# A macaron block (top-2 expert FFN, Mamba SSM, expert FFN again) as a raw Bass kernel: five engines software-pipelined over pairs of sequences with hand-counted semaphores

A Trainium2 kernel in raw Bass, reviewed for correctness before it was run.

## The reference

~~~python
import numpy as np
import jax
import jax.numpy as jnp
def _softmax(x, axis=-1):
    return jax.nn.softmax(x, axis=axis)
def _gelu(x):
    return jax.nn.gelu(x, approximate=True)
def _silu(x):
    return jax.nn.silu(x)
def _sigmoid(x):
    return jax.nn.sigmoid(x)
def _layernorm(x, axis=-1, eps=1e-05):
    m = jnp.mean(x, axis=axis, keepdims=True)
    v = jnp.var(x, axis=axis, keepdims=True)
    return (x - m) / jnp.sqrt(v + eps)
def _scatter_add(tgt, idx, src, axis=0):
    return tgt.at[idx].add(src)
def _segment_sum(src, seg, n):
    return jax.ops.segment_sum(src, seg, n)
kernel_name = 'mk_macaron_d1_jaxref_r8_24705e'
def setup_inputs(seed: int=0):
    np.random.seed(seed)
    _w = jnp.asarray
    def _L0_attn_setup():
        import jax, jax.numpy as jnp
        import numpy as np
        D_MODEL = 128
        D_INNER = 256
        D_STATE = 16
        DT_RANK = 64
        D_CONV = 4
        EPS = 1e-05
        B_SZ, L = (2, 256)
        def _silu(x):
            return x * jax.nn.sigmoid(x)
        key = jax.random.key(seed)
        ks = jax.random.split(key, 8)
        s = 0.02
        inp = {'x': jax.random.normal(ks[0], (B_SZ, L, D_MODEL), jnp.float32), 'in_proj_w': jax.random.normal(ks[1], (D_MODEL, 2 * D_INNER), jnp.float32) * s, 'conv_w': jax.random.normal(ks[2], (D_INNER, 1, D_CONV), jnp.float32) * s, 'conv_b': jnp.zeros((D_INNER,), jnp.float32), 'x_proj_w': jax.random.normal(ks[3], (D_INNER, DT_RANK + 2 * D_STATE), jnp.float32) * s, 'dt_proj_w': jax.random.normal(ks[4], (DT_RANK, D_INNER), jnp.float32) * s, 'dt_proj_b': jax.random.normal(ks[5], (D_INNER,), jnp.float32) * s, 'A_log': jnp.log(jnp.broadcast_to(jnp.arange(1, D_STATE + 1, dtype=jnp.float32), (D_INNER, D_STATE))), 'D': jnp.ones((D_INNER,), jnp.float32), 'out_proj_w': jax.random.normal(ks[6], (D_INNER, D_MODEL), jnp.float32) * s, 'norm_w': jnp.ones((D_MODEL,), jnp.float32)}
        return inp
    _L0_attn_in = _L0_attn_setup()
    def _L0_ffn_setup():
        import jax, jax.numpy as jnp
        import numpy as np
        TOP_K = 2
        key = jax.random.key(seed)
        k0, k1, k2, k3 = jax.random.split(key, 4)
        B, T, C, E, F = (4, 256, 128, 8, 512)
        x = jax.random.normal(k0, (B, T, C), dtype=jnp.float32)
        gate_w = jax.random.normal(k1, (C, E), dtype=jnp.float32) * 0.02
        w1 = jax.random.normal(k2, (E, C, F), dtype=jnp.float32) * 0.02
        w2 = jax.random.normal(k3, (E, F, C), dtype=jnp.float32) * 0.02
        return {'x': x, 'gate_w': gate_w, 'w1': w1, 'w2': w2}
    _L0_ffn_in = _L0_ffn_setup()
    _d = {'L0_attn_x': _L0_attn_in['x'], 'L0_attn_in_proj_w': _L0_attn_in['in_proj_w'], 'L0_attn_conv_w': _L0_attn_in['conv_w'], 'L0_attn_conv_b': _L0_attn_in['conv_b'], 'L0_attn_x_proj_w': _L0_attn_in['x_proj_w'], 'L0_attn_dt_proj_w': _L0_attn_in['dt_proj_w'], 'L0_attn_dt_proj_b': _L0_attn_in['dt_proj_b'], 'L0_attn_A_log': _L0_attn_in['A_log'], 'L0_attn_D': _L0_attn_in['D'], 'L0_attn_out_proj_w': _L0_attn_in['out_proj_w'], 'L0_attn_norm_w': _L0_attn_in['norm_w'], 'L0_ffn_gate_w': _L0_ffn_in['gate_w'], 'L0_ffn_w1': _L0_ffn_in['w1'], 'L0_ffn_w2': _L0_ffn_in['w2']}
    _x0 = _d['L0_attn_x']
    _d['L0_attn_x'] = jax.random.normal(jax.random.fold_in(jax.random.key(seed), 1), (16, 256, 128), dtype=_x0.dtype)
    del _x0
    return _d
def reference(L0_attn_x, L0_attn_in_proj_w, L0_attn_conv_w, L0_attn_conv_b, L0_attn_x_proj_w, L0_attn_dt_proj_w, L0_attn_dt_proj_b, L0_attn_A_log, L0_attn_D, L0_attn_out_proj_w, L0_attn_norm_w, L0_ffn_gate_w, L0_ffn_w1, L0_ffn_w2):
    def _L0_attn_ref(x, in_proj_w, conv_w, conv_b, x_proj_w, dt_proj_w, dt_proj_b, A_log, D, out_proj_w, norm_w):
        import jax, jax.numpy as jnp
        import numpy as np
        D_MODEL = 128
        D_INNER = 256
        D_STATE = 16
        DT_RANK = 64
        D_CONV = 4
        EPS = 1e-05
        B_SZ, L = (2, 256)
        def _silu(x):
            return x * jax.nn.sigmoid(x)
        b, l, d = x.shape
        xn = x * jax.lax.rsqrt(jnp.mean(x * x, axis=-1, keepdims=True) + EPS) * norm_w
        x_and_res = xn @ in_proj_w
        xi, res = jnp.split(x_and_res, 2, axis=-1)
        xc = jax.lax.conv_general_dilated(xi.transpose(0, 2, 1), conv_w, window_strides=(1,), padding=[(D_CONV - 1, 0)], feature_group_count=D_INNER, dimension_numbers=('NCH', 'OIH', 'NCH')) + conv_b[None, :, None]
        xi = _silu(xc.transpose(0, 2, 1))
        x_dbl = xi @ x_proj_w
        delta, Bm, Cm = jnp.split(x_dbl, [DT_RANK, DT_RANK + D_STATE], axis=-1)
        delta = jax.nn.softplus(delta @ dt_proj_w + dt_proj_b)
        A = -jnp.exp(A_log)
        deltaA = jnp.exp(delta[..., None] * A)
        deltaB_u = delta[..., None] * Bm[:, :, None, :] * xi[..., None]
        def step(state, inputs):
            dA_t, dBu_t, C_t = inputs
            state = dA_t * state + dBu_t
            y_t = jnp.einsum('bdn,bn->bd', state, C_t)
            return (state, y_t)
        state0 = jnp.zeros((b, D_INNER, D_STATE), xi.dtype)
        _, ys = jax.lax.scan(step, state0, (deltaA.transpose(1, 0, 2, 3), deltaB_u.transpose(1, 0, 2, 3), Cm.transpose(1, 0, 2)))
        y = ys.transpose(1, 0, 2) + xi * D
        y = y * _silu(res)
        out = y @ out_proj_w + x
        return out
    def _L0_ffn_ref(x, gate_w, w1, w2):
        import jax, jax.numpy as jnp
        import numpy as np
        TOP_K = 2
        E = gate_w.shape[-1]
        probs = jax.nn.softmax(x @ gate_w, axis=-1)
        topw, topi = jax.lax.top_k(probs, TOP_K)
        topw = topw / topw.sum(axis=-1, keepdims=True)
        combine = (jax.nn.one_hot(topi, E, dtype=x.dtype) * topw[..., None]).sum(axis=-2)
        def body(acc, params):
            w1_i, w2_i, cw = params
            h = jax.nn.gelu(x @ w1_i, approximate=False)
            return (acc + cw[..., None] * (h @ w2_i), None)
        acc0 = jnp.zeros_like(x)
        out, _ = jax.lax.scan(body, acc0, (w1, w2, jnp.moveaxis(combine, -1, 0)))
        return out
    x = L0_attn_x
    x = x + 0.5 * _L0_ffn_ref(_layernorm(x, axis=-1), L0_ffn_gate_w, L0_ffn_w1, L0_ffn_w2)
    x = x + _L0_attn_ref(_layernorm(x, axis=-1), L0_attn_in_proj_w, L0_attn_conv_w, L0_attn_conv_b, L0_attn_x_proj_w, L0_attn_dt_proj_w, L0_attn_dt_proj_b, L0_attn_A_log, L0_attn_D, L0_attn_out_proj_w, L0_attn_norm_w)
    x = x + 0.5 * _L0_ffn_ref(_layernorm(x, axis=-1), L0_ffn_gate_w, L0_ffn_w1, L0_ffn_w2)
    return x
_drawn_inputs = setup_inputs
def setup_inputs(seed=0):
    import zlib
    import numpy as np
    out = dict(_drawn_inputs(seed))
    spreads = {'L0_attn_conv_b': (0.0, 0.8), 'L0_attn_D': (1.0, 0.6), 'L0_attn_norm_w': (1.0, 0.6)}
    factors = {'L0_attn_in_proj_w': 8.0,
     'L0_attn_conv_w': 8.0,
     'L0_attn_x_proj_w': 8.0,
     'L0_attn_dt_proj_w': 8.0,
     'L0_attn_dt_proj_b': 8.0,
     'L0_attn_A_log': 8.0,
     'L0_attn_out_proj_w': 8.0}
    for name, (base, spread) in spreads.items():
        noise = np.random.default_rng([zlib.crc32(name.encode()), seed]).standard_normal(out[name].shape)
        drawn = base * np.exp(spread * noise) if base else spread * noise
        out[name] = jnp.asarray(drawn.astype(out[name].dtype))
    for name, factor in factors.items():
        out[name] = (out[name] * factor).astype(out[name].dtype)
    return out
~~~

## The kernel

A first version; none has passed the check yet.

The kernel keeps all activations and weights in SBUF and works on pairs of sequences (four 128-token tiles). One trip overlaps the first FFN of pair j, the SSM of pair j-1 and the second FFN of pair j-2; two peeled trips open the pipeline, a `Fori` runs the full trips and two more trips close it. Each trip is divided into slots in which PE, ACT and DVE each do their FFN step and their SSM step, ordered by cumulative semaphore counts that `Stages` computes from j. The SSM recurrence runs as a vector-engine scan over the concatenated state, half and time axes, with B and C broadcast over partitions by bf16 selection matmuls on a three-way split.

~~~python
import concourse.bass as bass
from concourse import mybir
from contextlib import ExitStack
F32 = mybir.dt.float32
BF16 = mybir.dt.bfloat16
I32 = mybir.dt.int32
U32 = mybir.dt.uint32
ALU = mybir.AluOpType
ACT = mybir.ActivationFunctionType
P = 128
BATCH, SEQ, C = 16, 256, 128
E, F = 8, 512
DI, NST, RANK, TAPS = 256, 16, 64, 4
EPS = 1e-5
RSQRT_GUESS = float(0x5F3759DF)
TILES = BATCH * SEQ // P
PAIR_TILES = 4
PAIRS = TILES // PAIR_TILES
SEQ_TILES = SEQ // P
TOK = PAIR_TILES * P
KF = F // P
HALVES = DI // P
XP = RANK + 2 * NST
BC = 2 * NST
UNITS = NST // 2
UNIT = 2 * HALVES * SEQ
FIRST_FULL, END_FULL, LAST = 2, PAIRS, PAIRS + 1
SEQ_START = (0, 14)
TRANSPOSE, CONV, GATE, XPROJ, DTPROJ = range(5)
UNIT0 = 5
SUM_LAG = 2
YFIN = UNIT0 + UNITS + SUM_LAG
OUTP = YFIN + 1
class Stages:
    def __init__(self, j, ffn1, ssm, ffn2):
        self.j, self.ffn1, self.ssm, self.ffn2 = j, ffn1, ssm, ffn2
        self.steps = [(s, e) for e in range(E) for s in ((1, 0) if ffn1 and ffn2 else (0,) if ffn1 else (1,))]
        self.slots = max(2 * len(self.steps) + 3, SEQ_START[1] + OUTP + 1 if ssm else 0)
        self.routes = [s for s in (1, 0) if (ffn2, ffn1)[1 - s]]
        full = not isinstance(j, int)
        self.ffn_before = 16 * j - 16 if full else {0: 0, 1: 8, PAIRS: 16 * PAIRS - 16, LAST: 16 * PAIRS - 8}[j]
        self.routes_before = 2 * j - 2 if full else {0: 0, 1: 1, PAIRS: 2 * PAIRS - 2, LAST: 2 * PAIRS - 1}[j]
        self.seqs_before = 2 * j - 2 if full or j else 0
        uses = 2 * (UNITS + 6)
        self.front_before = 2 * self.routes_before + uses * (j - 1 if full or j else 0)
        order = [(w, "route", s) for s in self.routes for w in ("rows", "logits")]
        if ssm:
            for slot in range(self.slots):
                for q, at in self.seq_tasks(slot):
                    if at in (TRANSPOSE, CONV, GATE, XPROJ, DTPROJ, OUTP) or UNIT0 <= at < UNIT0 + UNITS:
                        order.append((at, "seq", q))
        self.front_at = {use: n for n, use in enumerate(order)}
    def seq_tasks(self, slot):
        if not self.ssm:
            return []
        return [(q, slot - SEQ_START[q]) for q in range(2) if 0 <= slot - SEQ_START[q] <= OUTP]
    def front(self, *use):
        return self.front_before + self.front_at[use]
    def rows(self, stage=None, q=None):
        before = self.routes_before + self.seqs_before
        return before + (self.routes.index(stage) if q is None else len(self.routes) + q)
    def pair(self, stage):
        return self.j - (2 if stage else 0)
def some(count):
    return not isinstance(count, int) or count > 0
def macaron_mamba_moe(nc, x, in_proj_w, conv_w, conv_b, x_proj_w, dt_proj_w, dt_proj_b, A_log, D,
                      out_proj_w, norm_w, gate_w, w1, w2, out):
    ctx = ExitStack()
    with ctx:
        def sb(name, shape, dt=F32):
            return ctx.enter_context(nc.sbuf_tensor(name, shape, dt))
        def ps(name, shape):
            return ctx.enter_context(nc.psum_tensor(name, shape, F32))
        def sem(name):
            return ctx.enter_context(nc.semaphore(name))
        x_rows = x.rearrange("b (s p) c -> p (b s) c", p=P)
        out_rows = out.rearrange("b (s p) c -> p (b s) c", p=P)
        x_all = sb("x_all", [P, TILES, C])
        w1_sb = sb("w1_sb", [P, E, F])
        w2_sb = sb("w2_sb", [P, E, KF, C])
        gate_sb = sb("gate_sb", [P, E])
        inproj_sb = sb("inproj_sb", [P, 2 * DI])
        taps_sb = sb("taps_sb", [P, DI, TAPS])
        normw_sb = sb("normw_sb", [P, 1])
        convw_sb = sb("convw_sb", [P, TAPS, DI])
        resw_sb = sb("resw_sb", [P, DI])
        convb_sb = sb("convb_sb", [P, HALVES])
        dtb_sb = sb("dtb_sb", [P, HALVES])
        d_sb = sb("d_sb", [P, HALVES])
        alog_sb = sb("alog_sb", [P, HALVES, NST])
        a_sb = sb("a_sb", [P, HALVES, NST])
        xproj_sb = sb("xproj_sb", [P, HALVES, XP])
        xbc_sb = sb("xbc_sb", [P, HALVES, 3, BC])
        dtproj_sb = sb("dtproj_sb", [RANK, DI])
        outproj_sb = sb("outproj_sb", [P, HALVES, C])
        ident = sb("ident", [P, P])
        pick = sb("pick", [3 * BC, BC, P], BF16)
        expert_ids = sb("expert_ids", [P, E])
        rows = sb("rows", [P, PAIR_TILES, C])
        stats = sb("stats", [P, PAIR_TILES, 6])
        moments = sb("moments", [P, PAIR_TILES, 2])
        rs_in = sb("rs_in", [P, PAIR_TILES])
        rs_half = sb("rs_half", [P, PAIR_TILES])
        rs_int = sb("rs_int", [P, PAIR_TILES], I32)
        rs_t = sb("rs_t", [P, PAIR_TILES])
        rstd = sb("rstd", [P, PAIR_TILES])
        rstd2 = sb("rstd2", [P, PAIR_TILES])
        rms_in = sb("rms_in", [P, PAIR_TILES])
        lnT = [sb(f"lnT{s}", [P, TOK]) for s in range(2)]
        combine_w = [sb(f"combine_w{s}", [P, PAIR_TILES, E]) for s in range(2)]
        logits = sb("logits", [P, PAIR_TILES, E])
        top = sb("top", [P, PAIR_TILES, 8])
        top_at = sb("top_at", [P, PAIR_TILES, 8], U32)
        top_atf = sb("top_atf", [P, PAIR_TILES, 2])
        top_gap = sb("top_gap", [P, PAIR_TILES])
        top_exp = sb("top_exp", [P, PAIR_TILES])
        top_sum = sb("top_sum", [P, PAIR_TILES])
        top_w = sb("top_w", [P, PAIR_TILES, 2])
        onehot = sb("onehot", [P, 2, PAIR_TILES, E])
        hT = sb("hT", [P, 2, KF, TOK])
        xnT = sb("xnT", [P, TAPS - 1 + SEQ])
        lrow = sb("lrow", [P, SEQ_TILES, C])
        xi = sb("xi", [P, 2, HALVES, SEQ])
        sres = sb("sres", [P, 2, HALVES, SEQ])
        rank_sb = sb("rank_sb", [RANK, SEQ])
        bc_f = sb("bc_f", [3 * BC, SEQ])
        bc_mid = sb("bc_mid", [3 * BC, SEQ], BF16)
        bc3 = sb("bc3", [3 * BC, SEQ], BF16)
        z = sb("z", [P, HALVES, SEQ])
        zneg = sb("zneg", [P, HALVES, SEQ])
        ez = sb("ez", [P, HALVES, SEQ])
        ez1 = sb("ez1", [P, HALVES, SEQ])
        lnz = sb("lnz", [P, HALVES, SEQ])
        delta = sb("delta", [P, HALVES, SEQ])
        udx = sb("udx", [P, HALVES, SEQ])
        NDA = 4
        dA = sb("dA", [P, NDA, 2, HALVES, SEQ])
        dBu = sb("dBu", [P, 2, HALVES, SEQ])
        state = sb("state", [P, 2, 2, HALVES, SEQ])
        cs = sb("cs", [P, 2, 2, SEQ])
        prod = sb("prod", [P, 2, 2, HALVES, SEQ])
        yskip = sb("yskip", [P, HALVES, SEQ])
        yT = sb("yT", [P, HALVES, SEQ])
        hP = ps("hP", [P, 2, 2, TOK])
        oP = ps("oP", [P, PAIR_TILES, C])
        front = ps("front", [P, TOK])
        bP = ps("bP", [P, 2, SEQ])
        yP = ps("yP", [P, HALVES, SEQ])
        x0_in = sem("x0_in")
        x_in = sem("x_in")
        w_in = sem("w_in")
        small_in = sem("small_in")
        ident_ready = sem("ident_ready")
        ident_zero = sem("ident_zero")
        a_exp_ready = sem("a_exp_ready")
        a_ready = sem("a_ready")
        ssm_weights_ready = sem("ssm_weights_ready")
        rows_ready = sem("rows_ready")
        front_full = sem("front_full")
        front_read = sem("front_read")
        gap_ready = sem("gap_ready")
        gap_exp_ready = sem("gap_exp_ready")
        h_full = sem("h_full")
        gelu_done = sem("gelu_done")
        o_full = sem("o_full")
        combined = sem("combined")
        sp_arg = sem("sp_arg")
        sp_act = sem("sp_act")
        delta_ready = sem("delta_ready")
        dA_ready = sem("dA_ready")
        bc3_ready = sem("bc3_ready")
        b_full = sem("b_full")
        b_read = sem("b_read")
        scan_done = sem("scan_done")
        prod_done = sem("prod_done")
        sum_done = sem("sum_done")
        y_ready = sem("y_ready")
        out_done = sem("out_done")
        block = ctx.enter_context(nc.Block())
        SMALL_DMAS = 11
        W_DMAS = 5
        def iterations(eng, body):
            body(Stages(0, True, False, False))
            body(Stages(1, True, True, False))
            with eng.Fori(FIRST_FULL, END_FULL) as j:
                body(Stages(j, True, True, True))
            body(Stages(PAIRS, False, True, True))
            body(Stages(LAST, False, False, True))
        @block.sync
        def _(sp):
            sp.dma_start(x_all[:, 0:PAIR_TILES, :], x_rows[:, 0:PAIR_TILES, :]).then_inc(x0_in, 16)
            sp.dma_start(gate_sb[:, :], gate_w).then_inc(w_in, 16)
            for e in range(0, E, E // 2):
                sp.dma_start(w1_sb[:, e:e + E // 2, :], w1[e:e + E // 2].rearrange("e c f -> c e f")).then_inc(w_in, 16)
                sp.dma_start(w2_sb[:, e:e + E // 2, :, :],
                             w2[e:e + E // 2].rearrange("e (k p) c -> p e k c", p=P)).then_inc(w_in, 16)
            sp.dma_start(x_all[:, PAIR_TILES:, :], x_rows[:, PAIR_TILES:, :]).then_inc(x_in, 16)
            def body(st):
                if st.ffn2:
                    sp.wait_ge(combined, st.ffn_before + len(st.steps))
                    t = st.pair(1) * PAIR_TILES
                    sp.dma_start(out_rows[:, bass.ds(t, PAIR_TILES), :],
                                 x_all[:, bass.ds(t, PAIR_TILES), :]).then_inc(out_done, 16)
            iterations(sp, body)
            sp.wait_ge(out_done, 16 * PAIRS)
        @block.gpsimd
        def _(pool):
            pool.memset(ident[:, :], 0.0).then_inc(ident_zero, 1)
            pool.wait_ge(ident_zero, 1)
            pool.affine_select(out=ident[:, :], in_=ident[:, :], compare_op=ALU.not_equal, fill=1.0,
                               base=0, pattern=[[-1, P]], channel_multiplier=1).then_inc(ident_ready, 1)
            pool.iota(expert_ids[:, :], [[1, E]], base=0, channel_multiplier=0,
                      allow_small_or_imprecise_dtypes=True).then_inc(ident_ready, 1)
            def body(st):
                for slot in range(st.slots):
                    for q, at in st.seq_tasks(slot):
                        if UNIT0 <= at < UNIT0 + UNITS:
                            k = at - UNIT0
                            u = (st.seqs_before + q) * UNITS + k
                            pool.wait_ge(scan_done, u + 1)
                            pool.wait_ge(front_read, st.front(at, "seq", q) + 1)
                            if some(u - 1):
                                pool.wait_ge(sum_done, u - 1)
                            pool.tensor_tensor(prod[:, k % 2], state[:, k % 2],
                                               cs[:, k % 2].unsqueeze(2).broadcast_to([P, 2, HALVES, SEQ]),
                                               ALU.mult).then_inc(prod_done, 1)
            iterations(pool, body)
        @block.scalar
        def _(act):
            act.dma_start(inproj_sb[:, :], in_proj_w).then_inc(small_in, 16)
            act.dma_start(taps_sb[:, :, :], conv_w.rearrange("d o k -> (o d) k").partition_broadcast(P)).then_inc(small_in, 16)
            act.dma_start(normw_sb[:, :], norm_w.rearrange("(p o) -> p o", o=1)).then_inc(small_in, 16)
            with nc.allow_non_contiguous_dma(reason="vectors of 256 over partitions"):
                act.dma_start(convb_sb[:, :], conv_b.rearrange("(h p) -> p h", p=P)).then_inc(small_in, 16)
                act.dma_start(dtb_sb[:, :], dt_proj_b.rearrange("(h p) -> p h", p=P)).then_inc(small_in, 16)
                act.dma_start(d_sb[:, :], D.rearrange("(h p) -> p h", p=P)).then_inc(small_in, 16)
            act.dma_start(alog_sb[:, :, :], A_log.rearrange("(h p) n -> p h n", p=P)).then_inc(small_in, 16)
            act.dma_start(xproj_sb[:, :, :], x_proj_w.rearrange("(h p) n -> p h n", p=P)).then_inc(small_in, 16)
            act.dma_start(dtproj_sb[:, :], dt_proj_w).then_inc(small_in, 16)
            act.dma_start(outproj_sb[:, :, :], out_proj_w.rearrange("(h p) n -> p h n", p=P)).then_inc(small_in, 16)
            act.dma_start(xbc_sb[:, :, 0, :], x_proj_w[:, RANK:XP].rearrange("(h p) n -> p h n", p=P)).then_inc(small_in, 16)
            act.wait_ge(small_in, 16 * SMALL_DMAS)
            act.preload_act_table_set("natural_log_exp_and_others")
            act.activation(a_sb[:, :, :], alog_sb[:, :, :], ACT.Exp).then_inc(a_exp_ready, 1)
            def body(st):
                for r, s in enumerate(st.routes):
                    act.preload_act_table_set("natural_log_exp_and_others")
                    act.wait_ge(gap_ready, st.routes_before + r + 1)
                    act.activation(top_exp[:, :], top_gap[:, :], ACT.Exp).then_inc(gap_exp_ready, 1)
                for slot in range(st.slots):
                    i = slot // 2
                    if slot % 2 == 0 and i < len(st.steps):
                        f = st.ffn_before + i
                        act.preload_act_table_set("gelu_and_others")
                        if some(f - 1):
                            act.wait_ge(o_full, f - 1)
                        for g in range(2):
                            act.wait_ge(h_full, 2 * f + g + 1)
                            act.activation(hT[:, i % 2, 2 * g:2 * g + 2, :], hP[:, g], ACT.Gelu).then_inc(gelu_done, 1)
                    for q, at in st.seq_tasks(slot):
                        m = st.seqs_before + q
                        if at == CONV:
                            act.preload_act_table_set("silu_and_others")
                            act.wait_ge(front_full, st.front(at, "seq", q) + 1)
                            if some(m - 1):
                                act.wait_ge(y_ready, m - 1)
                            for h in range(HALVES):
                                ins = act.activation(xi[:, q, h, :], front[:, h * SEQ:(h + 1) * SEQ], ACT.Silu,
                                                     bias=convb_sb[:, h:h + 1])
                            ins.then_inc(front_read, 1)
                        if at == GATE:
                            act.preload_act_table_set("silu_and_others")
                            act.wait_ge(front_full, st.front(at, "seq", q) + 1)
                            act.activation(sres[:, q, :, :], front[:, :].rearrange("p (h t) -> p h t", h=HALVES),
                                           ACT.Silu).then_inc(front_read, 1)
                        if at == DTPROJ:
                            act.preload_act_table_set("natural_log_exp_and_others")
                            act.wait_ge(sp_arg, 2 * m + 1)
                            act.activation(ez[:, :, :], zneg[:, :, :], ACT.Exp).then_inc(sp_act, 1)
                            act.wait_ge(sp_arg, 2 * m + 2)
                            act.activation(lnz[:, :, :], ez1[:, :, :], ACT.Ln).then_inc(sp_act, 1)
                        if UNIT0 <= at < UNIT0 + UNITS:
                            k = at - UNIT0
                            if k % 2 == 0:
                                act.preload_act_table_set("natural_log_exp_and_others")
                                if k == 0:
                                    act.wait_ge(delta_ready, m + 1)
                                for kk in (k, k + 1):
                                    u = m * UNITS + kk
                                    if some(u - NDA + 1):
                                        act.wait_ge(scan_done, u - NDA + 1)
                                    for n in range(2):
                                        for h in range(HALVES):
                                            ins = act.activation(dA[:, kk % NDA, n, h, 1:SEQ], delta[:, h, 1:SEQ], ACT.Exp,
                                                                 scale=a_sb[:, h, 2 * kk + n:2 * kk + n + 1])
                                    ins.then_inc(dA_ready, 1)
                            u = m * UNITS + k
                            act.wait_ge(front_full, st.front(at, "seq", q) + 1)
                            if some(u - 1):
                                act.wait_ge(prod_done, u - 1)
                            act.activation(cs[:, k % 2], front[:, :].rearrange("p (n t) -> p n t", n=2),
                                           ACT.Copy).then_inc(front_read, 1)
            act.wait_ge(a_ready, 1)
            iterations(act, body)
        @block.vector
        def _(dve):
            def rsqrt(dst, src, eps):
                n = slice(0, src.shape[1])
                dve.tensor_scalar(rs_in[:, n], src, eps, None, ALU.add)
                dve.drain()
                dve.tensor_scalar(rs_int[:, n], rs_in[:, n].bitcast(I32), 1, None, ALU.logical_shift_right)
                dve.tensor_scalar(rs_half[:, n], rs_in[:, n], -0.5, None, ALU.mult)
                dve.drain()
                dve.tensor_scalar(dst.bitcast(I32), rs_int[:, n], -1.0, RSQRT_GUESS, ALU.mult, ALU.add)
                dve.drain()
                for _ in range(3):
                    dve.tensor_tensor(rs_t[:, n], dst, dst, ALU.mult)
                    dve.drain()
                    dve.tensor_tensor(rs_t[:, n], rs_t[:, n], rs_half[:, n], ALU.mult)
                    dve.drain()
                    dve.scalar_tensor_tensor(dst, rs_t[:, n], 1.5, dst, ALU.add, ALU.mult)
                    dve.drain()
            def mean_and_var(t0, n):
                for i in range(n):
                    dve.bn_stats(stats[:, i, :], x_all[:, bass.ds(t0 + i, 1), :].squeeze(1))
                dve.drain()
                for i in range(n):
                    dve.bn_aggr(moments[:, i, :], stats[:, i, :])
                dve.drain()
            dve.wait_ge(small_in, 16 * SMALL_DMAS)
            dve.tensor_scalar(inproj_sb[:, :], inproj_sb[:, :], normw_sb[:, 0:1], None, ALU.mult)
            dve.memset(xnT[:, 0:TAPS - 1], 0.0)
            dve.memset(dA[:, :, :, :, 0:1], 0.0)
            dve.drain()
            for k in range(TAPS):
                dve.tensor_tensor(convw_sb[:, k, :], inproj_sb[:, 0:DI], taps_sb[:, :, k], ALU.mult)
            dve.tensor_copy(resw_sb[:, :], inproj_sb[:, DI:])
            for part in (1, 2):
                dve.tensor_copy(xbc_sb[:, :, part, :], xbc_sb[:, :, 0, :])
            dve.wait_ge(ident_ready, 2)
            for part in range(3):
                r = slice(part * BC, (part + 1) * BC)
                dve.tensor_copy(pick[r], ident[r, r].unsqueeze(2).broadcast_to([BC, BC, P]))
            dve.drain()
            dve.wait_ge(a_exp_ready, 1)
            dve.tensor_scalar(a_sb[:, :, :], a_sb[:, :, :], -1.0, None, ALU.mult).then_inc(a_ready, 1)
            def body(st):
                for n, s in enumerate(st.routes):
                    t0 = st.pair(s) * PAIR_TILES
                    if s == 0 and isinstance(st.j, int):
                        dve.wait_ge(x_in if st.j else x0_in, 16)
                    mean_and_var(t0, PAIR_TILES)
                    rsqrt(rstd[:, :], moments[:, :, 1], EPS)
                    for i in range(PAIR_TILES):
                        ins = dve.tensor_scalar(rows[:, i, :], x_all[:, bass.ds(t0 + i, 1), :].squeeze(1),
                                                moments[:, i, 0:1], rstd[:, i:i + 1], ALU.subtract, ALU.mult)
                    ins.then_inc(rows_ready, 1)
                    dve.wait_ge(front_full, st.front("rows", "route", s) + 1)
                    dve.tensor_copy(lnT[s][:, :], front[:, :]).then_inc(front_read, 1)
                    dve.wait_ge(front_full, st.front("logits", "route", s) + 1)
                    dve.tensor_copy(logits[:, :, :].rearrange("p t e -> p (t e)"),
                                    front[:, 0:PAIR_TILES * E]).then_inc(front_read, 1)
                    dve.drain()
                    for i in range(PAIR_TILES):
                        dve.max(top[:, i, :], logits[:, i, :])
                    dve.drain()
                    dve.tensor_tensor(top_gap[:, :], top[:, :, 1], top[:, :, 0], ALU.subtract).then_inc(gap_ready, 1)
                    for i in range(PAIR_TILES):
                        dve.max_index(top_at[:, i, :], top[:, i, :], logits[:, i, :])
                    dve.drain()
                    dve.tensor_copy(top_atf[:, :, :], top_at[:, :, 0:2])
                    dve.wait_ge(gap_exp_ready, st.routes_before + n + 1)
                    dve.tensor_scalar(top_sum[:, :], top_exp[:, :], 1.0, None, ALU.add)
                    dve.drain()
                    dve.reciprocal(top_sum[:, :], top_sum[:, :])
                    dve.drain()
                    dve.tensor_scalar(top_w[:, :, 0], top_sum[:, :], 0.5, None, ALU.mult)
                    dve.scalar_tensor_tensor(top_w[:, :, 1], top_exp[:, :], 0.5, top_sum[:, :], ALU.mult, ALU.mult)
                    full = [P, PAIR_TILES, E]
                    for k in range(2):
                        dve.tensor_tensor(onehot[:, k], expert_ids[:, :].unsqueeze(1).broadcast_to(full),
                                          top_atf[:, :, k:k + 1].broadcast_to(full), ALU.is_equal)
                    dve.drain()
                    for k in range(2):
                        dve.tensor_tensor(onehot[:, k], onehot[:, k], top_w[:, :, k:k + 1].broadcast_to(full), ALU.mult)
                    dve.drain()
                    dve.tensor_tensor(combine_w[s][:, :, :], onehot[:, 0], onehot[:, 1], ALU.add)
                    dve.drain()
                for slot in range(st.slots):
                    i = slot // 2 - 2
                    if slot % 2 == 0 and 0 <= i < len(st.steps):
                        s, e = st.steps[i]
                        t0 = st.pair(s) * PAIR_TILES
                        dve.wait_ge(o_full, st.ffn_before + i + 1)
                        for t in range(PAIR_TILES):
                            xt = x_all[:, bass.ds(t0 + t, 1), :].squeeze(1)
                            ins = dve.scalar_tensor_tensor(xt, oP[:, t, :], combine_w[s][:, t, e:e + 1], xt,
                                                           ALU.mult, ALU.add)
                        ins.then_inc(combined, 1)
                        dve.drain()
                    for q, at in st.seq_tasks(slot):
                        m = st.seqs_before + q
                        t0 = (st.j - 1) * PAIR_TILES + q * SEQ_TILES
                        xs = x_all[:, bass.ds(t0, SEQ_TILES), :]
                        if at == TRANSPOSE:
                            mean_and_var(t0, SEQ_TILES)
                            rsqrt(rstd[:, 0:SEQ_TILES], moments[:, 0:SEQ_TILES, 1], EPS)
                            dve.tensor_tensor(rms_in[:, 0:SEQ_TILES], rstd[:, 0:SEQ_TILES], rstd[:, 0:SEQ_TILES], ALU.mult)
                            dve.drain()
                            dve.tensor_tensor(rms_in[:, 0:SEQ_TILES], rms_in[:, 0:SEQ_TILES],
                                              moments[:, 0:SEQ_TILES, 1], ALU.mult)
                            dve.drain()
                            rsqrt(rstd2[:, 0:SEQ_TILES], rms_in[:, 0:SEQ_TILES], EPS)
                            for i in range(SEQ_TILES):
                                dve.tensor_scalar(lrow[:, i, :], x_all[:, bass.ds(t0 + i, 1), :].squeeze(1),
                                                  moments[:, i, 0:1], rstd[:, i:i + 1], ALU.subtract, ALU.mult)
                            dve.drain()
                            for i in range(SEQ_TILES):
                                ins = dve.tensor_scalar(rows[:, i, :], lrow[:, i, :], rstd2[:, i:i + 1], None, ALU.mult)
                            ins.then_inc(rows_ready, 1)
                            dve.tensor_tensor(xs, xs, lrow[:, :, :], ALU.add)
                            dve.wait_ge(front_full, st.front(at, "seq", q) + 1)
                            dve.tensor_copy(xnT[:, TAPS - 1:], front[:, 0:SEQ]).then_inc(front_read, 1)
                        if at == XPROJ:
                            dve.wait_ge(front_full, st.front(at, "seq", q) + 1)
                            dve.tensor_copy(rank_sb[:, :], front[0:RANK, 0:SEQ])
                            dve.tensor_copy(bc_f[:, :], front[0:3 * BC, SEQ:2 * SEQ])
                            dve.tensor_copy(bc3[:, :], front[0:3 * BC, SEQ:2 * SEQ]).then_inc(front_read, 1)
                            dve.drain()
                            dve.tensor_tensor(bc_f[:, :], bc_f[:, :], bc3[:, :], ALU.subtract)
                            dve.drain()
                            dve.tensor_copy(bc_mid[:, :], bc_f[:, :])
                            dve.drain()
                            dve.tensor_copy(bc3[BC:2 * BC, :], bc_mid[BC:2 * BC, :])
                            dve.tensor_tensor(bc3[2 * BC:3 * BC, :], bc_f[2 * BC:3 * BC, :], bc_mid[2 * BC:3 * BC, :],
                                              ALU.subtract)
                            dve.drain()
                            dve.sem_inc(bc3_ready, 1)
                        if at == DTPROJ:
                            dve.wait_ge(front_full, st.front(at, "seq", q) + 1)
                            for h in range(HALVES):
                                ins = dve.tensor_scalar(z[:, h, :], front[:, h * SEQ:(h + 1) * SEQ],
                                                        dtb_sb[:, h:h + 1], None, ALU.add)
                            ins.then_inc(front_read, 1)
                            dve.drain()
                            dve.scalar_tensor_tensor(zneg[:, :, :], z[:, :, :], -1.0, z[:, :, :], ALU.mult,
                                                     ALU.min).then_inc(sp_arg, 1)
                            dve.wait_ge(sp_act, 2 * m + 1)
                            dve.tensor_scalar(ez1[:, :, :], ez[:, :, :], 1.0, None, ALU.add).then_inc(sp_arg, 1)
                            dve.drain()
                            dve.scalar_tensor_tensor(ez[:, :, :], ez1[:, :, :], -1.0, ez[:, :, :], ALU.add, ALU.subtract)
                            dve.drain()
                            dve.wait_ge(sp_act, 2 * m + 2)
                            dve.tensor_tensor(lnz[:, :, :], lnz[:, :, :], ez[:, :, :], ALU.subtract)
                            dve.drain()
                            if some(m):
                                dve.wait_ge(dA_ready, m * UNITS)
                            dve.scalar_tensor_tensor(delta[:, :, :], z[:, :, :], 0.0, lnz[:, :, :], ALU.max,
                                                     ALU.add).then_inc(delta_ready, 1)
                            dve.drain()
                            dve.tensor_tensor(udx[:, :, :], delta[:, :, :], xi[:, q, :, :], ALU.mult)
                            dve.drain()
                        if UNIT0 <= at < UNIT0 + UNITS:
                            k = at - UNIT0
                            u = m * UNITS + k
                            shape = [P, 2, HALVES, SEQ]
                            dve.wait_ge(b_full, u + 1)
                            dve.tensor_tensor(dBu[:, :, :, :], udx[:, :, :].unsqueeze(1).broadcast_to(shape),
                                              bP[:, :, :].unsqueeze(2).broadcast_to(shape), ALU.mult).then_inc(b_read, 1)
                            dve.drain()
                            dve.wait_ge(dA_ready, u + 1)
                            if some(u - 1):
                                dve.wait_ge(prod_done, u - 1)
                            dve.tensor_tensor_scan(state[:, k % 2].rearrange("p n h t -> p (n h t)"),
                                                   dA[:, k % NDA].rearrange("p n h t -> p (n h t)"),
                                                   dBu[:, :, :, :].rearrange("p n h t -> p (n h t)"),
                                                   0.0, ALU.mult, ALU.add).then_inc(scan_done, 1)
                            dve.drain()
                        if at == YFIN:
                            dve.wait_ge(sum_done, (m + 1) * UNITS)
                            for h in range(HALVES):
                                dve.scalar_tensor_tensor(yskip[:, h, :], xi[:, q, h, :], d_sb[:, h:h + 1], yP[:, h, :],
                                                         ALU.mult, ALU.add)
                            dve.drain()
                            dve.tensor_tensor(yT[:, :, :], yskip[:, :, :], sres[:, q], ALU.mult).then_inc(y_ready, 1)
                        if at == OUTP:
                            dve.wait_ge(front_full, st.front(at, "seq", q) + 1)
                            dve.tensor_tensor(xs, xs, front[:, 0:SEQ_TILES * C].rearrange("p (t c) -> p t c", c=C),
                                              ALU.add).then_inc(front_read, 1)
                            dve.drain()
            dve.sem_inc(ssm_weights_ready, 1)
            iterations(dve, body)
        @block.tensor
        def _(pe):
            pe.wait_ge(ident_ready, 2)
            def body(st):
                if isinstance(st.j, int) and st.j == 1:
                    pe.wait_ge(ssm_weights_ready, 1)
                for s in st.routes:
                    pe.wait_ge(rows_ready, st.rows(stage=s) + 1)
                    before = st.front("rows", "route", s)
                    if some(before):
                        pe.wait_ge(front_read, before)
                    for t in range(PAIR_TILES):
                        ins = pe.transpose(front[:, t * P:(t + 1) * P], rows[:, t, :], ident[:, :])
                    ins.then_inc(front_full, 1)
                    pe.wait_ge(front_read, before + 1)
                    if isinstance(st.j, int) and st.j == 0:
                        pe.wait_ge(w_in, 16 * W_DMAS)
                    for t in range(PAIR_TILES):
                        ins = pe.matmul(front[:, t * E:(t + 1) * E], lnT[s][:, t * P:(t + 1) * P], gate_sb[:, :],
                                        start=True, stop=True)
                    ins.then_inc(front_full, 1)
                for slot in range(st.slots):
                    i = slot // 2
                    if slot % 2 == 0 and i < len(st.steps):
                        s, e = st.steps[i]
                        f = st.ffn_before + i
                        for g in range(2):
                            if some(2 * f + g - 1):
                                pe.wait_ge(gelu_done, 2 * f + g - 1)
                            for k in range(2):
                                c0 = (2 * g + k) * P
                                ins = pe.matmul(hP[:, g, k, :], w1_sb[:, e, c0:c0 + P], lnT[s][:, :], start=True, stop=True)
                            ins.then_inc(h_full, 1)
                    i = slot // 2 - 1
                    if slot % 2 == 1 and 0 <= i < len(st.steps):
                        s, e = st.steps[i]
                        f = st.ffn_before + i
                        pe.wait_ge(gelu_done, 2 * f + 2)
                        if some(f):
                            pe.wait_ge(combined, f)
                        for t in range(PAIR_TILES):
                            for k in range(KF):
                                ins = pe.matmul(oP[:, t, :], hT[:, i % 2, k, t * P:(t + 1) * P], w2_sb[:, e, k, :],
                                                start=k == 0, stop=k == KF - 1)
                        ins.then_inc(o_full, 1)
                    for q, at in st.seq_tasks(slot):
                        m = st.seqs_before + q
                        if ((at, "seq", q)) in st.front_at:
                            before = st.front(at, "seq", q)
                            if at >= UNIT0 and at < UNIT0 + UNITS:
                                u = m * UNITS + at - UNIT0
                                if at == UNIT0:
                                    pe.wait_ge(bc3_ready, m + 1)
                                if some(u):
                                    pe.wait_ge(b_read, u)
                                for n in range(2):
                                    ins = pe.matmul(bP[:, n, :], pick[:, 2 * (at - UNIT0) + n, :], bc3[:, :],
                                                    start=True, stop=True)
                                ins.then_inc(b_full, 1)
                            if some(before):
                                pe.wait_ge(front_read, before)
                            if at == TRANSPOSE:
                                pe.wait_ge(rows_ready, st.rows(q=q) + 1)
                                for t in range(SEQ_TILES):
                                    ins = pe.transpose(front[:, t * P:(t + 1) * P], rows[:, t, :], ident[:, :])
                            elif at == CONV:
                                for h in range(HALVES):
                                    for k in range(TAPS):
                                        ins = pe.matmul(front[:, h * SEQ:(h + 1) * SEQ], convw_sb[:, k, h * P:(h + 1) * P],
                                                        xnT[:, k:k + SEQ], start=k == 0, stop=k == TAPS - 1)
                            elif at == GATE:
                                for h in range(HALVES):
                                    ins = pe.matmul(front[:, h * SEQ:(h + 1) * SEQ], resw_sb[:, h * P:(h + 1) * P],
                                                    xnT[:, TAPS - 1:], start=True, stop=True)
                            elif at == XPROJ:
                                for h in range(HALVES):
                                    ins = pe.matmul(front[0:RANK, 0:SEQ], xproj_sb[:, h, 0:RANK], xi[:, q, h, :],
                                                    start=h == 0, stop=h == HALVES - 1)
                                for h in range(HALVES):
                                    ins = pe.matmul(front[0:3 * BC, SEQ:2 * SEQ],
                                                    xbc_sb[:, h].rearrange("p r n -> p (r n)"), xi[:, q, h, :],
                                                    start=h == 0, stop=h == HALVES - 1)
                            elif at == DTPROJ:
                                for h in range(HALVES):
                                    ins = pe.matmul(front[:, h * SEQ:(h + 1) * SEQ], dtproj_sb[:, h * P:(h + 1) * P],
                                                    rank_sb[:, :], start=True, stop=True)
                            elif at == OUTP:
                                pe.wait_ge(y_ready, m + 1)
                                for t in range(SEQ_TILES):
                                    for h in range(HALVES):
                                        ins = pe.matmul(front[:, t * C:(t + 1) * C], yT[:, h, t * P:(t + 1) * P],
                                                        outproj_sb[:, h, :], start=h == 0, stop=h == HALVES - 1)
                            else:
                                for n in range(2):
                                    ins = pe.matmul(front[:, n * SEQ:(n + 1) * SEQ], pick[:, NST + 2 * (at - UNIT0) + n, :],
                                                    bc3[:, :], start=True, stop=True)
                            ins.then_inc(front_full, 1)
                        k = at - UNIT0 - SUM_LAG
                        if 0 <= k < UNITS:
                            u = m * UNITS + k
                            if k == 0 and some(m):
                                pe.wait_ge(y_ready, m)
                            pe.wait_ge(prod_done, u + 1)
                            for n in range(2):
                                ins = pe.matmul(yP[:, :, :].rearrange("p h t -> p (h t)"), ident[:, :],
                                                prod[:, k % 2, n].rearrange("p h t -> p (h t)"),
                                                start=k == 0 and n == 0, stop=k == UNITS - 1 and n == 1)
                            ins.then_inc(sum_done, 1)
            iterations(pe, body)
_INS = ["L0_attn_x", "L0_attn_in_proj_w", "L0_attn_conv_w", "L0_attn_conv_b", "L0_attn_x_proj_w",
        "L0_attn_dt_proj_w", "L0_attn_dt_proj_b", "L0_attn_A_log", "L0_attn_D", "L0_attn_out_proj_w",
        "L0_attn_norm_w", "L0_ffn_gate_w", "L0_ffn_w1", "L0_ffn_w2"]
def kernel(**inputs):
    import numpy as _np
    import concourse.bacc as _bacc
    from concourse import mybir as _mybir
    from concourse.bass_utils import run_bass_kernel_spmd as _run
    nc = _bacc.Bacc("TRN2", target_bir_lowering=False, num_devices=1)
    arrays, args = {}, []
    for name in _INS:
        a = _np.ascontiguousarray(inputs[name])
        arrays[f"in_{name}"] = a
        args.append(nc.dram_tensor(f"in_{name}", a.shape, _mybir.dt.from_np(a.dtype), kind="ExternalInput").ap())
    out = nc.dram_tensor("out", (BATCH, SEQ, C), F32, kind="ExternalOutput").ap()
    macaron_mamba_moe(nc, *args, out)
    r = _run(nc, [arrays], core_ids=[0])
    return r.results[0]["out"]
~~~

## The check

The check is the build for the chip, then a run in the instruction-level simulator with its race detector on. The run must end, and the outputs must be finite and agree with the reference within bounds. The ways it can end:

A. it passes
B. a data race: two accesses to the same memory (SBUF, PSUM or DRAM) that nothing orders, a PSUM bank conflict among them
C. a semaphore race: a wait that different increments can meet, or an increment or clear that is not ordered with a wait and can change what the wait sees
D. deadlock or hang: instructions wait on each other for ever, whether the build finds the cycle, the simulator stops, or the run times out
E. NaN or inf turns up in an output or on the way
F. wrong values: finite, but they differ from the reference by more than the check allows
G. a read of memory that was never written or still holds another tile's data, or an access out of bounds
H. the build refuses the kernel: no space, an operand or instruction that the hardware rules do not allow, or a check of the builder such as low-precision accumulation
I. the chip stops the program with an error

## The review, before the run

**Counts over trips.** `ffn_before` is 0, 8, 16j-16, 112, 120, which matches 8, 8, six trips of 16, 8, 8. `routes_before` is 0, 1, 2j-2, 14, 15. One SSM trip uses `front` 2*(8+6)=28 times, and `front_before` follows that. `rows` in the last trip expects 15+16=31 earlier increments, which is right. The DMA totals agree: 11 on `small_in`, 5 on `w_in`, 8 outputs against `16 * PAIRS`. The last combine falls at slot 34 of 35, and the last OUTP at slot 30.

**`front` (one PSUM bank, many users).** PE waits for every earlier read (`pe.wait_ge(front_read, before)`) before each use. Increments from ACT and DVE are therefore serialized through PE, and no count can be met by the wrong reader. Both sides take their order from the same `front_at` list. In slots 14 to 16, where the two sequences overlap, q0 comes before q1 on every engine.

**PSUM.** `hP` takes 4 banks; `oP`, `front`, `bP` and `yP` take one each, exactly 8. `yP` accumulates over eight units in its own bank with one start, so no other group clears its bits. Elsewhere groups in one bank run one after another.

**FFN buffers.**
- `hP[g]`: `2 * f + g - 1` is the count after the previous gelu of that group.
- `hT[i % 2]`: `o_full >= f - 1` covers step f-2, and parity holds because `ffn_before` is a multiple of 8.
- `oP`: `combined >= f`.
- `lnT` is rewritten only after a `front_full` that follows all older matmuls in PE order.

**SSM buffers.**
- `dA` has four slots: `scan_done >= u - NDA + 1`.
- `state` and `cs`: `prod_done >= u - 1`; `prod`: `sum_done >= u - 1`; `bP`: `b_read >= u`.
- `delta` waits for `dA_ready >= m * UNITS`.
- `xi` and `sres` wait for `y_ready >= m - 1`; `yP` waits for `y_ready >= m`.
- `bc3` and `rank_sb` are rewritten after a later `front_full`, so old PE reads are over.

**Same-engine hazards.** Dependent DVE pairs have a `drain()` or a cross-engine wait between them. Pool's memset and `affine_select` are separated by `ident_zero`.

**Deadlock.** The ACT gelu at slot 2i needs the o matmul at slot 2i-1, which needs the combine at slot 2i-2, which needs the o matmul at slot 2i-3. The PE sum of unit k-2 at slot k needs Pool, which needs DVE and ACT from slot k-2. DTPROJ alternates `sp_arg` and `sp_act` within one slot without a cycle.

**Initialisation and space.** `xnT[:, 0:3]` and the t=0 column of `dA` are set to zero; only 1:SEQ is rewritten. SBUF adds up to about 165 KiB per partition, below the roughly 208 KiB usable that the Trainium skill's page "SBUF — State Buffer" gives.

**Numerics.** The conv taps fold into `convw_sb` with shifted `xnT`, which matches left padding 3. The RMS input var*rstd² is exact algebra. The softplus correction keeps small exponentials. A reaches -16^8, about -4.3e9, and `Exp` of that is a finite 0. The three-part bf16 split carries about 24 bits. A top-2 flip at a near tie would move a token only slightly.

**Hardware rules.** Each DVE op has at most one PSUM tensor; Pool and DMA never touch PSUM. Partition starts are 0, 32 and 64 and equal between operands.

**Least trusted places.**
- Builder details that the code cannot settle: `conv_w.rearrange("d o k -> (o d) k")` merges a size-1 axis in front, set names such as `"silu_and_others"` must exist, and the full trips create many register-valued waits and offsets.
- The integer shift with immediate 1 in `rsqrt` must be encoded as an integer.
- `dve.drain()` followed by `dve.sem_inc(bc3_ready, 1)` relies on the drain holding the sequencer. The skill's page "PSUM — Partial Sum Buffer" prefers the increment on the drain itself.

None of these is shown to be wrong by the text.

A 66%, B 7%, C 4%, D 3%, E 2%, F 5%, G 1%, H 11%, I 1%.

Forecast: A.

## The result

The version passed the check.

## Why

The pass fits a reading in which every shared buffer has a count that closes it. These places carried the most risk. All slips named below are not run.

**`front`, one bank shared by three engines.** PE issues `pe.wait_ge(front_read, before)` ahead of each use but the first (`before + 1` for the logits), so every earlier read has finished. DVE and ACT both increment `front_read`, but the next reader is released only by a later `front_full`. Increments therefore cannot change places. The totals hold too: `uses` is 28 per SSM trip, and `front_before` adds two per earlier route. A wrong `uses` would shift the `front` counts of every trip from the third on.

The same count carries data. `xi`, `xnT`, `lnT` and `rank_sb` have no ready semaphore of their own; PE may read them because `front_read` rises on or after the instruction that fills them. In XPROJ the increment is on the last of three copies. On the first copy, it would have let DTPROJ overwrite `front` during the other two.

**`dA` slots.** Unit u reuses the slot of unit u-4. ACT waits for `scan_done` of u-3, which means u-4 has finished. The `prod_done` wait of the last `cs` copy that ACT issued before it already implies this, since Pool waits for the scan, so the slot is closed twice.

**The scan across joined axes.** DVE scans four runs of 256 steps (two states, two halves) as one row. `dve.memset(dA[:, :, :, :, 0:1], 0.0)` and the ACT range `1:SEQ` keep a zero at each start, so no state crosses a boundary. An ACT range from 0 would carry state into the next half or state index, giving finite wrong values.

**`state`, `cs`, `prod`, `bP`.** Two-deep buffers wait for unit u-2 (`prod_done` or `sum_done` at least u-1), and the single `bP` waits for `b_read` at least u. `UNITS` is 8, so `k % 2` keeps its parity from one sequence to the next.

**Accumulation.** `yP` has a bank to itself and one start per sequence (`start=k == 0 and n == 0`). In `oP` and in the CONV use of `front`, each group ends before the next starts in the same bank. A start clears bits and leaves data, so finished columns survive. With the k loop outside the t loop in `oP`, a later start would have cleared the bits of groups still open, and partial sums would have been lost.

**FFN across trips.** `ffn_before` runs 0, 8, 16j-16, 112, 120. The peeled trips thus join the six looped trips without a gap, and `hT[i % 2]` keeps its parity.

**`rsqrt`.** The vector engine computes in fp32, so the magic constant, above 2^30, is rounded to a multiple of 128 and `rs_int` to coarse steps too. That moves the guess by roughly 1e-5 relative. The guess is already a few per cent off, and three Newton steps take that well below fp32 resolution.

**Residual and routing.** The SSM adds both `lrow` and the projection to `xs`, as the reference does. The factor 0.5 of each FFN sits in `top_w`.

The evidence does not settle which waits were needed in practice, since no run with a part left out is shown. The error bounds and the margin under them are not shown either. The build points the review raised, such as the `conv_w` rearrange and the table-set names, are settled only by the pass.

## On a chip

The Trainium skill's page "ScalarE: Activation LUTs" reports `exp` off by up to 165 ULP on trn2, and the kernel uses `Exp`, `Ln`, `Silu` and `Gelu`, whose errors flow into the recurrence and the top-2 weights. The simulator pass leaves open whether the separate `dve.sem_inc(bc3_ready, 1)` after `dve.drain()` waits for the drain on silicon; the code puts the increment beside the drain, not on it, and nothing shown settles this.

## The review in hindsight

The forecast was right. The deciding step was the `front` paragraph: PE waits for all earlier reads before each use, so two engines can increment `front_read` without ambiguity. The counts over the peeled and looped trips then closed the other buffers.

Two places were thinner than they looked. On `rsqrt` the review asked only that the shift be encoded as an integer. It did not work out the magic-constant line, `dve.tensor_scalar(dst.bitcast(I32), rs_int[:, n], -1.0, RSQRT_GUESS, ALU.mult, ALU.add)`, which does fp32 arithmetic on integers far above 2^24. The result is harmless, but only because the Newton steps absorb the rounding, and that needed saying.

"A top-2 flip at a near tie would move a token only slightly" came with no numbers. A flip between second and third place swaps a whole expert, so the claim rests on the expert outputs being small against x, which the 0.02 weight scale suggests.

The review also did not say that `front_read` is the only ready signal PE has for `xi`, `xnT`, `lnT` and `rank_sb`.

## What to carry to other kernels

When several engines increment one semaphore, look for the one engine that serializes them, and check that every engine derives its counts from the same ordered list. When a "buffer read" count also announces that a copy is ready, check that the increment is on the last instruction of the group. In a software pipeline with peeled trips, write out the starting count of each trip and check that buffer parity survives the seams. Where PSUM groups share a bank, check that each one ends before the next starts.
